# A change to a kernel

A Trainium2 kernel in raw Bass. Each change is traced through the code before it is run; then its result is given, and at the end why.

## The inputs

The reference program's inputs, by name, type and shape:

~~~text
x: float32 [4, 1024, 256]
ctx_1024: float32 [4, 77, 256]
mask_Bx1xSxS2_if1: int32 [4, 1, 1024, 77]
L0_attn_Wq: float32 [256, 256]
L0_attn_Wk: float32 [256, 256]
L0_attn_Wv: float32 [256, 256]
L0_attn_Wf1: float32 [256, 16]
L0_attn_Wf2: float32 [16, 256]
L0_attn_Wg: float32 [256, 16]
L0_attn_Wo1: float32 [256, 16]
L0_attn_Wo2: float32 [16, 256]
L0_attn_ln_w: float32 [256]
L0_attn_Wout: float32 [256, 256]
L0_xattn_Wq: float32 [256, 256]
L0_xattn_Wk: float32 [256, 256]
L0_xattn_Wv: float32 [256, 256]
L0_xattn_Wo: float32 [256, 256]
L0_xattn_bo: float32 [256]
L0_ffn_centroids: float32 [8, 256]
L0_ffn_routing_bias: float32 [8]
L0_ffn_Wfc_r: float32 [8, 1024, 256]
L0_ffn_Wproj_r: float32 [8, 256, 1024]
L0_ffn_Wfc_sh: float32 [2, 1024, 256]
L0_ffn_Wproj_sh: float32 [2, 256, 1024]
~~~

## The kernel

This version passes the check below. Parts that the changes do not touch are left out, as marked.

~~~python
from contextlib import ExitStack
import concourse.bass as bass
from concourse import mybir
F32 = mybir.dt.float32
I32 = mybir.dt.int32
ALU = mybir.AluOpType
ACT = mybir.ActivationFunctionType
AX = mybir.AxisListType
B, N, D = 4, 1024, 256
H, HD = 16, 16
SK = 77
NSH, NR, F = 2, 8, 1024
NE = NSH + NR
P = 128
KC = D // P
FG = F // P
W = B * P
TILES = N // P
QH = 4
HV, HC = 8, 4
CH = 2
NV = 2 * CH
NCH = 32
SB = CH * NCH
NSB = N // SB
R = P // SB
Q = P // NCH
O_FIRST = (3 * N - N) // 3
KEEP = O_FIRST // SB
FIRST_BOUND = O_FIRST // P
RING = 4
EH = HD + NV
QK = 2
MAX_PASSES = W // P
LN_EPS = 1e-5
NORM_EPS = 1e-12
# ... lines 37 to 43 stand in the diff
LAY_KEPT = LAY + 2 * CH
KC_SLOTS = W_COL, K_COL, V_COL, E_COL, XK_COL = range(5)
EXPERTS = range(NE)
LATE = NE - 5
STEP = 8
ROUTE = 25
def decoder_layer(nc, x, xT, ctxT, mask, wkv, wqr, wf1, wf2, wg, wo1, wo2, ln_w, wout,
                  cqT, ckT, cvT, coT, cbo, centT, rbias, wfcT, wpT, out):
    with ExitStack() as ctx:
        def sb(name, shape, dt=F32):
            return ctx.enter_context(nc.sbuf_tensor(name, shape, dt))
        def sem(name):
# ... lines 56 to 68 stand in the diff
        low_rank = sb("low_rank", [4 * HD + 1, D])
        w_f2, w_o2, c_bo = low_rank[0:HD], low_rank[2 * HD:3 * HD], low_rank[4 * HD:4 * HD + 1]
# ... lines 71 to 98 left out
        o_rows = sb("o_rows", [P, B, D])
        rt = sb("rt", [P, B, 2 * NR])
# ... lines 101 to 113 stand in the diff
        fc = sb("fc", [P, 2, KC, F])
# ... lines 115 to 125 stand in the diff
        xf1T = sb("xf1T", [HD, P])
        graw = sb("graw", [P, H])
# ... lines 128 to 144 left out
        SE = sb("SE", [P, RING, HV, EH])
        oprod = sb("oprod", [P, 2, CH, HV, EH])
# ... lines 147 to 171 stand in the diff
        LN_GATE, LN_1, LN_2, LN_3 = range(4)
        xT_v = xT.rearrange("b (c p) t -> p c b t", p=P)
# ... lines 174 to 193 left out
        def _(sp):
# ... lines 195 to 224 left out
            def period(p, m=None, f=None, load=None, bound=False, stored=None, ahead=R, stores=(None,) * R):
                def xt(j):
                    if j < ahead:
                        load_xt(p * R + (j + 2))
                def used(tile, i):
                    if tile is not None:
                        next_expert(tile, i)
                def outputs(j):
                    if stores[j] is not None:
                        store_o(stores[j])
                xt(0)
                used(f, LATE)
                if load is not None:
                    next_tile(load)
                used(f, LATE + 1)
                if not bound:
                    xt(1)
                used(f, LATE + 2)
                outputs(0)
                used(f, LATE + 3)
                used(f, LATE + 4)
                used(m, 0)
                if bound:
                    xt(1)
                used(m, 1)
                used(m, 2)
                if f is not None:
                    store_tile(f)
                used(m, 3)
                if bound:
                    if stored is not None:
                        store_tile(stored)
                    for e in EXPERTS[4:8]:
                        used(m, e)
                outputs(1)
                if not bound:
                    used(m, 4)
                elif m < TILES - 1:
                    used(m, 8)
                    used(m, 9)
# ... lines 265 to 272 left out
            sp.dma_start(hT[:, 2].rearrange("p (c n) -> p c n", c=KC), chunked(ckT)).then_inc(ctx_in, 16)
            sp.dma_start(hT[:, 3].rearrange("p (c n) -> p c n", c=KC), chunked(cvT)).then_inc(ctx_in, 16)
            load_xt(1)
            load_tile(0)
            for dst, src in ((c_q[:, :, :], cqT), (c_o[:, :, :], coT), (cent[:, :, 0], centT), (cent[:, :, 1], centT), (w_o1[:, :, :], wo1), (w_out[:, :, :], wout)):
                sp.dma_start(dst, chunked(src)).then_inc(xattn_w_in, 16)
            sp.dma_start(w_o2, wo2).then_inc(xattn_w_in, 16)
            sp.dma_start(c_bo, row(cbo)).then_inc(xattn_w_in, 16)
            sp.dma_start(r_bias[:, 1], row(rbias)).then_inc(xattn_w_in, 16)
# ... lines 282 to 289 stand in the diff
            period(6, 5, load=6, bound=True, stores=(12, 13))
            period(7, 6, load=7, bound=True, stored=5, ahead=0, stores=(14, 15))
            period(8, 7, bound=True, stored=6, ahead=0)
            store_tile(7)
            sp.wait_ge(out_stored, 16 * TILES + 1)
        @block.tensor
        def _(pe):
            mm = nc.tensor.matmul
# ... lines 298 to 352 left out
            def scores(m):
                for b in range(B):
                    for two in range(2):
                        if b:
                            pe.wait_ge(sc_sb, m * (2 * B) + (2 * b + two - 1))
                        for half in range(2):
                            for j in range(2):
                                rows = slice(QK * HD * (2 * two + j), QK * HD * (2 * two + j + 1))
# ... lines 361 to 370 left out
            def weigh_values(m, b):
                pe.wait_ge(eT_sb, m * (4 * B) + (4 * b + 4))
                for h in range(H):
                    rows = slice(h % 8 // 2 * 2 * HD, (h % 8 // 2 + 1) * 2 * HD)
# ... lines 375 to 403 left out
            def shared(m, e, between=lambda: None):
                par = e % 2
# ... lines 406 to 423 left out
                if e == 0:
                    pe.wait_ge(acc_sb, m * 2 + 1)
# ... lines 426 to 429 left out
                    ins = down(g)
                ins.then_inc(expert_used[par], 1)
# ... lines 432 to 476 stand in the diff
                    i = mm(ps[:, ACC + b // 2, (b % 2) * D:(b % 2 + 1) * D], twice[:, :], x2f[:, b], start=False, stop=b % 2 == 1)
                i.then_inc(acc_ps, 1)
# ... lines 479 to 488 stand in the diff
                    if q < preps:
                        prepare(p * R + (q // CH + 1), q % CH)
                def banks_read(q):
                    done = p * Q + (min(q, preps - 1) + CH + 1)
                    pe.wait_ge(kv_sb, min(done, NSB * CH) if isinstance(p, int) else done)
                def start():
                    if bound:
                        pe.wait_ge(gate_sb, m - FIRST_BOUND + 1)
# ... lines 497 to 524 left out
                if m is not None:
                    router(m)
                    shared(m, 0, lambda: places(m))
                    if bound and preps == Q:
                        pe.wait_ge(rt_sb, m + 1)
# ... lines 530 to 533 left out
                if upcoming is not None and not bound:
                    banks_read(3)
                    gate_rows(upcoming - FIRST_BOUND)
# ... lines 537 to 546 stand in the diff
                prepare(0, i)
            pe.wait_ge(ctx_in, 6 * 16)
            for half in range(KC):
# ... lines 550 to 552 left out
                i.then_inc(ctx_k_ps, 1)
            for b in range(B):
# ... lines 555 to 557 left out
                i.then_inc(ctx_v_ps, 1)
            pe.wait_ge(xattn_w_in, 10 * 16)
# ... lines 560 to 566 stand in the diff
            period(6, 5, bound=True, upcoming=6)
            period(7, 6, bound=True, preps=CH, upcoming=7)
            period(8, 7, bound=True, preps=0)
        @block.scalar
        def _(act):
            fn = nc.scalar.activation
# ... lines 573 to 616 left out
            def turn_weights(m, b):
                for q in range(H // QH):
                    act.wait_ge(eT_ps, m * (4 * B) + (4 * b + q + 1))
                    fn(eT[0:SK, q * QH:(q + 1) * QH].rearrange("k h g -> k (h g)"), ps[0:SK, TURNED[q], :], ACT.Copy
                       ).then_inc(eT_sb, 1)
            def weighed(m):
                for c in range(KC):
                    act.wait_ge(attT_ps, m * 2 + (c + 1))
                    fn(xtf[:, c], ps[:, WEIGHED[c], :], ACT.Copy).then_inc(attT_sb, 1)
            def router(m):
                out_of_banks(x2T, x2T_ps, x2T_sb, m)
# ... lines 628 to 639 stand in the diff
                    fn(hT[:, g % 4], ps[:, UP + g % 2, :], ACT.Gelu).then_inc(sh_gelu, 1)
                    if g == 3:
                        between()
# ... lines 643 to 701 stand in the diff
            def period(p, m=None, f=None, bound=False, preps=Q, upcoming=None):
                def prep(q):
                    if q < preps:
                        prepare(p * R + (q // CH + 1), q % CH)
                def start():
                    prep(0)
                    prep(1)
                    if bound:
                        project_rows(m - FIRST_BOUND)
                def attend():
                    if m is not None:
                        queries(m)
                        scores(m)
                def weigh():
                    if bound and upcoming is not None:
                        gate_rows(upcoming - FIRST_BOUND)
                    if m is not None:
                        exponentials(m, 0)
                        for b in range(B):
                            if b + 1 < B:
                                exponentials(m, b + 1)
                            turn_weights(m, b)
                        weighed(m)
                    if not bound:
                        prep(2)
                        prep(3)
                last_experts(f, (start, attend, weigh, lambda: None, lambda: None))
                if m is not None:
                    router(m)
                    shared(m, 0, lambda: weights(m))
                    if bound:
                        prep(2)
                        prep(3)
                    shared(m, 1)
                if upcoming is not None and not bound:
# ... lines 737 to 748 stand in the diff
            act.wait_ge(xattn_w_in, 10 * 16)
# ... lines 750 to 756 stand in the diff
            period(6, 5, bound=True, upcoming=6)
            period(7, 6, bound=True, preps=CH, upcoming=7)
            period(8, 7, bound=True, preps=0)
        @block.gpsimd
        def _(pool):
            tt = nc.gpsimd.tensor_tensor
            def rsqrt(kind, n):
                pool.wait_ge(ln_mv[kind], n * B + B)
# ... lines 765 to 770 stand in the diff
                kept = prep_of(sb_at) == PREP_KEPT
# ... lines 772 to 821 left out
            def prepare(sb_at, i, op):
# ... lines 823 to 829 stand in the diff
                    pool.wait_ge(step_done, base + (c * STEP + 4))
# ... lines 831 to 837 stand in the diff
                    tt(terms[:, :, :, NV], SE[:, (c - 1) % RING, :, 0:HD],
# ... lines 839 to 847 stand in the diff
                        for i, op in ops[n * len(ops) // left:(n + 1) * len(ops) // left]:
                            prepare(sb_at + 1, i, op)
            consts = 0
            def const(ins):
                nonlocal consts
                consts += 1
                ins.then_inc(pool_set, 1)
            def ordered():
                pool.wait_ge(pool_set, consts)
            memset, select = nc.gpsimd.memset, nc.gpsimd.affine_select
            for dst, value in ((ident[:, :], 0.0), (twice[:, :], 0.0), (before[:, :], 1.0), (ones[:, :], 1.0), (head_mask[:, :], 1.0),
# ... lines 859 to 865 stand in the diff
            const(select(out=ident[:, :], in_=ident[:, :], compare_op=ALU.not_equal, fill=1.0, base=0, pattern=[[-1, P]],
# ... lines 867 to 876 left out
            select(out=head_mask[:, :], in_=head_mask[:, :], compare_op=ALU.is_ge, fill=0.0, base=HD - 1, pattern=[[HD, 8]],
                   channel_multiplier=-1).then_inc(pool_const, 1)
# ... lines 879 to 898 stand in the diff
            red = nc.vector.tensor_reduce
            def due(t, first, count, at_once=1):
                return [i for i in range(count) if first + i // at_once == t]
            def layer_norm(t, at, kind, n, src, dst, ready=None):
                if t == at:
                    if ready is not None:
                        dve.wait_ge(*ready)
                    for b in range(B):
                        nc.vector.bn_stats(stats[:, b], src[:, b]).then_inc(ln_stats[kind], 1)
                    dve.wait_ge(ln_stats[kind], n * B + B)
                    dve.sem_inc(ln_seen[kind], 1)
                    for b in range(B):
                        nc.vector.bn_aggr(mv[:, b], stats[:, b]).then_inc(ln_mv[kind], 1)
                if t == at + 1:
                    dve.wait_ge(ln_rstd[kind], n * 2 + 2)
                    for b in range(B):
                        nc.vector.tensor_scalar(dst[:, b], src[:, b], mv[:, b, 0:1], rstd[:, b:b + 1], ALU.subtract, ALU.mult
                                                ).then_inc(ln_out[kind], 1)
# ... lines 917 to 934 left out
            def minima(t, m, at):
# ... lines 936 to 944 left out
            def shares(t, m, b, at):
# ... lines 946 to 952 left out
            def routing(m, part):
                raw_s, biased = rt[:, :, 0:NR], rt[:, :, NR:2 * NR]
                wide = lambda i: rone[:, i].unsqueeze(2).to_broadcast([P, B, NR])
                index = index8[:, :].unsqueeze(1).to_broadcast([P, B, NR])
                first_hot, second_hot = rbuf[:, 2], rbuf[:, 6]
                ts, copy = nc.vector.tensor_scalar, nc.vector.tensor_copy
                n = ROUTE_PARTS[part]
                def then(ins):
                    nonlocal n
                    n += 1
                    ins.then_inc(route, 1)
                def after():
                    dve.wait_ge(route, m * ROUTE + n)
# ... lines 966 to 988 left out
                if part == 4:
                    after()
                    tt(chosen[:, 0:B], first_hot, second_hot, ALU.add).then_inc(picked, 1)
                    then(tt(rbuf[:, 7], first_hot, second_hot, ALU.subtract))
                    after()
                    then(tt(rbuf[:, 7], rbuf[:, 7], raw_s, ALU.mult))
# ... lines 995 to 1026 stand in the diff
                if bound:
                    n = m - FIRST_BOUND
# ... lines 1029 to 1035 left out
                add_banks(t, at["resid"], x1[:, :, :], (wo_ps, m + 1), resid)
                layer_norm(t, at[LN_2], LN_2, m, x1[:, :, :], x2[:, :, :], (resid, m * 2 + 2))
# ... lines 1038 to 1045 stand in the diff
                    wide = src.unsqueeze(3).to_broadcast([P, src.shape[1], H, 2])
                    nc.vector.transpose(dst.rearrange("p n d -> p d n"), wide).then_inc(block_laid, 1)
                def by_d(src):
                    return src.rearrange("p (h d) -> p d h", h=H)
                dve.wait_ge(prep_pool, prep_before(sb_at + 1) if isinstance(sb_at, int) else sb_at * PREP + PREP)
                if later(sb_at):
                    dve.wait_ge(decayed, sb_at * NCH)
# ... lines 1053 to 1070 left out
            def steps(sb_at, keep, after=lambda t: None):
                base = sb_at * (NCH * STEP) + 2
# ... lines 1073 to 1112 left out
            def last_outputs(sb_at):
                n = sb_at - KEEP
                outputs(sb_at, NCH - 1)
                dve.wait_ge(o_sums, n * NCH + NCH)
                dve.wait_ge(o_stored, n * (CH * B * 16) + 1)
                for i in range(CH):
                    ins = nc.vector.transpose(otm[:, i].rearrange("p h a v -> p v (h a)"), osum[:, :, i].rearrange("p n v -> p v n"))
                ins.then_inc(o_ready, 1)
            def period(p, m=None, f=None, bound=False, keep=False):
                at = BOUND_AT if bound else FREE_AT
                def after(t):
# ... lines 1124 to 1129 stand in the diff
                    kept = keep and sb_at >= KEEP
                    steps(sb_at, kept, lambda t: after(j * SB + t))
                    if not isinstance(p, int) or sb_at + 1 < NSB:
                        lay_out(sb_at + 1)
                    if kept:
                        last_outputs(sb_at)
            for h in range(2):
                nc.vector.memset(SE[:, RING - 1, h * HC:(h + 1) * HC, 0:HD], 0.0).then_inc(step_done, 1)
# ... lines 1138 to 1143 left out
            for c in range(KC):
                dve.wait_ge(ctx_k_ps, c + 1)
                tt(keys[:, c], ps[:, UP + c, 0:B * SK].rearrange("p (b k) -> p b k", b=B).unsqueeze(2).to_broadcast([P, B, QK, SK]),
                   pair_mask[:, :].unsqueeze(1).unsqueeze(3).to_broadcast([P, B, QK, SK]), ALU.mult).then_inc(ctx_done, 1)
            for b in range(B):
                dve.wait_ge(ctx_v_ps, b // 2 * 2 + 2)
                for odd in range(2):
                    nc.vector.tensor_copy(
                        vals[:, b].rearrange("k (h o) d -> k o h d", o=2)[:, odd, :, odd * HD:(odd + 1) * HD],
                        ps[0:SK, ACC + b // 2, (b % 2) * D:(b % 2 + 1) * D].rearrange("k (h o d) -> k o h d", o=2, d=HD)[:, odd]
# ... lines 1154 to 1160 stand in the diff
            period(6, 5, bound=True, keep=True)
# ... lines 1162 to 1174 stand in the diff
           L0_ffn_Wproj_sh):
# ... lines 1176 to 1192 left out
    args = [nc.dram_tensor(k, a.shape, mybir.dt.from_np(a.dtype), kind="ExternalInput").ap() for k, a in arrays.items()]
    args.append(nc.dram_tensor("out_0", (TILES, P, B, D), F32, kind="ExternalOutput").ap())
    decoder_layer(nc, *args)
    r = run(nc, [arrays], core_ids=[0])
    rows = r.results[0]["out_0"].transpose(2, 0, 1, 3).reshape(B, N, D)
    return rows[:, np.argsort(order)]
~~~

## The check

Each version is built for the chip and then run in the instruction-level simulator with its race detector on. The run must end, and the outputs must be finite and agree with the reference within bounds. A version can fail by a data race, a semaphore race, a deadlock, NaN or inf, wrong values, a read of memory that it has not written, or a refusal by the build. The simulator fills memory that was never written with NaN and refuses most reads of bytes that still belong to an earlier tile.

## Change 1, to the kernel above

~~~diff
--- before.py
+++ after.py
@@ -37,7 +37,9 @@
 QSCALE = HD ** -0.5
 MASKED = 1e9 * QSCALE
 HUGE = 3e38
-FAR = 4096.0
+MAX_ALL = 2 * W // P + NR - 1
+REGION = MAX_ALL + 2
+MOVES = 2 * B
 PREP, PREP_KEPT = 42, 58
 PREP_FROM = 5
 LAY = CH + 2 * NV + 1
@@ -56,13 +58,12 @@
             return ctx.enter_context(nc.semaphore(name))
         ident, twice = sb("ident", [P, P]), sb("twice", [P, P])
         before, ones = sb("before", [P, P]), sb("ones", [P, P])
-        slots = sb("slots", [P, W + P])
         head_mask = sb("head_mask", [P, 8])
         pair_mask = sb("pair_mask", [P, QK])
         neg_half, neg_one, ln_eps = sb("neg_half", [P, H]), sb("neg_one", [P, H]), sb("ln_eps", [P, B])
         index8 = sb("index8", [P, NR])
-        pass_at = sb("pass_at", [1, MAX_PASSES])
-        lower = sb("lower", [1, NR + 1, NR])
+        pass_at = sb("pass_at", [P, MAX_PASSES])
+        lower = sb("lower", [P, NR + 1, NR])
         w_kv = sb("w_kv", [P, KC, 2 * D])
         w_q = sb("w_q", [P, KC, D])
         w_f1 = sb("w_f1", [P, KC, HD])
@@ -101,13 +102,17 @@
         rbuf = sb("rbuf", [P, 8, B, NR])
         rone = sb("rone", [P, 8, B])
         chosen = sb("chosen", [P, B + 1, NR])
-        w_tok = sb("w_tok", [P, B, NR])
-        neg_slot = sb("neg_slot", [P, B, NR])
-        over = sb("over", [1, NR, MAX_PASSES])
-        passes = sb("passes", [1, NR])
-        lterm = sb("lterm", [1, NR + 1, NR])
-        first_pass = sb("first_pass", [1, NR + 1])
+        w_tok = sb("w_tok", [P, 2, 2, B])
+        place = sb("place", [P, 2, B, NR])
+        over = sb("over", [P, NR, MAX_PASSES])
+        passes = sb("passes", [P, NR])
+        lterm = sb("lterm", [P, NR + 1, NR])
+        first_pass = sb("first_pass", [P, NR + 1])
+        first_row = sb("first_row", [P, NR])
+        row_of = sb("row_of", [P, 2, B])
+        rows = sb("rows", [P, 2, 2, B], I32)
         pass_base = sb("pass_base", [1, 1])
+        edges = sb("edges", [1, NR + 1])
         bounds = sb("bounds", [1, NR + 1], I32)
         x2f = sb("x2f", [P, B, D])
         x2T = xtf
@@ -115,11 +120,10 @@
         pj = sb("pj", [P, 2, FG, D])
         hT = sb("hT", [P, FG // 2, W])
         hR = hT[:, 0:2].rearrange("p a (g n) -> p (a g) n", n=P)
-        sel = sb("sel", [P, 2, B, P])
-        sel_w = sb("sel_w", [P, B, P])
-        selT = sb("selT", [P, B, P])
+        xg_rows = sb("xg_rows", [P, D])
         xg = sb("xg", [P, KC, P])
-        y = xg[:, :, :].rearrange("p c n -> p (c n)")
+        y = sb("y", [P, D])
+        y_back = sb("y_back", [P, 2, B, D])
         y_out = sb("y_out", [P, B, D])
         tiny = sb("tiny", [1, 1])
         xtp = sb("xtp", [P, KC, B, SB])
@@ -147,25 +151,29 @@
         osum = sb("osum", [P, NCH, CH, HV])
         otm = sb("otm", [P, CH, H, 2, HV])
         ps = ctx.enter_context(nc.psum_tensor("ps", [P, 8, 512], F32))
+        in_rows = [nc.dram_tensor(f"in_rows{i}", (REGION * P, D), F32, kind="Internal").ap() for i in range(2)]
+        out_rows = [nc.dram_tensor(f"out_rows{i}", (REGION * P, D), F32, kind="Internal").ap() for i in range(2)]
         ACC, UP, GATHER, A0, A1, PRE = 0, 2, 4, 5, 6, 7
         TURNED = UP, UP + 1, A0, A1
         WEIGHED = GATHER, PRE
         (attn_w_in, xattn_w_in, ctx_in, xt_in, expert_in0, expert_in1, tile_in, mask_in, o_stored, out_stored,
          pool_set, pool_const, dve_const, ctx_k_ps, ctx_v_ps, ctx_done, prep_a_ps, prep_b_ps, xf1_sb, fq_sb,
-         kv_sb, sum_seen, prep_pool, block_laid, block_seen, v_placed, step_done, decayed, o_terms, o_sums, o_ready,
-         cap_half, cap_done, x1T_ps, x1T_sb, q_ps, q_sb, sc_ps, sc_sb, capped, min_done, exp_done, eT_ps, eT_sb,
-         rden_done, shares_done, attT_ps, attT_sb, wo_ps, resid, x2T_ps, x2f_sb, x2T_sb, rt_ps, rt_sb, route,
-         w_done, picked, pos_ps, bounds_done, bounds_seen_pe, bounds_seen_act, gx_ps, gx_sb, xo1_ps, xo1_sb, gate_ps,
-         gate_sb, gated, wout_scaled, gT_ps, gT_sb, wout_ps, x_plus, sh_ps, sh_gelu, expert_used0, expert_used1, acc_ps,
-         acc_sb, warm, far_first, far_next, sel_first, sel_next, selw_done, gather_ps, xg_sb, up_ps, gelu_done, selT_ps, selT_sb, y_ps, y_sb) = map(sem, """
-            attn_w_in xattn_w_in ctx_in xt_in expert_in0 expert_in1 tile_in mask_in o_stored out_stored pool_set
-            pool_const dve_const ctx_k_ps ctx_v_ps ctx_done prep_a_ps prep_b_ps xf1_sb fq_sb kv_sb sum_seen
-            prep_pool block_laid block_seen v_placed step_done decayed o_terms o_sums o_ready cap_half cap_done x1T_ps
-            x1T_sb q_ps q_sb sc_ps sc_sb capped min_done exp_done eT_ps eT_sb rden_done shares_done attT_ps
-            attT_sb wo_ps resid x2T_ps x2f_sb x2T_sb rt_ps rt_sb route w_done picked pos_ps bounds_done bounds_seen_pe
-            bounds_seen_act gx_ps gx_sb xo1_ps xo1_sb gate_ps gate_sb gated wout_scaled gT_ps gT_sb wout_ps x_plus sh_ps
-            sh_gelu expert_used0 expert_used1 acc_ps acc_sb warm far_first far_next sel_first sel_next selw_done gather_ps xg_sb up_ps
-            gelu_done selT_ps selT_sb y_ps y_sb""".split())
+         kv_sb, sum_seen, prep_pool, block_laid, v_placed, step_done, decayed, o_terms, o_sums, o_ready,
+         cap_half, cap_done, x1T_ps, x1T_sb, q_ps, q_sb, sc_ps, sc_sb, capped, min_done, exp_done, eT_ps,
+         eT_sb, rden_done, shares_done, attT_ps, attT_sb, wo_ps, resid, x2T_ps, x2f_sb, x2T_sb, rt_ps, rt_sb,
+         route, w_done, picked, pos_ps, bounds_done, bounds_seen_pe, bounds_seen_act, gx_ps, gx_sb, xo1_ps,
+         xo1_sb, gate_ps, gate_sb, gated, wout_scaled, gT_ps, gT_sb, wout_ps, x_plus, sh_ps, sh_gelu,
+         expert_used0, expert_used1, acc_ps, acc_sb, warm, rows_done, scattered, xg_in, turn_ps, xg_sb, up_ps,
+         gelu_done, y_ps, y_sb, y_stored, y_complete, gathered, combined, rows_zeroed) = map(sem, """
+            attn_w_in xattn_w_in ctx_in xt_in expert_in0 expert_in1 tile_in mask_in o_stored out_stored
+            pool_set pool_const dve_const ctx_k_ps ctx_v_ps ctx_done prep_a_ps prep_b_ps xf1_sb fq_sb kv_sb
+            sum_seen prep_pool block_laid v_placed step_done decayed o_terms o_sums o_ready cap_half
+            cap_done x1T_ps x1T_sb q_ps q_sb sc_ps sc_sb capped min_done exp_done eT_ps eT_sb rden_done
+            shares_done attT_ps attT_sb wo_ps resid x2T_ps x2f_sb x2T_sb rt_ps rt_sb route w_done picked
+            pos_ps bounds_done bounds_seen_pe bounds_seen_act gx_ps gx_sb xo1_ps xo1_sb gate_ps gate_sb
+            gated wout_scaled gT_ps gT_sb wout_ps x_plus sh_ps sh_gelu expert_used0 expert_used1 acc_ps
+            acc_sb warm rows_done scattered xg_in turn_ps xg_sb up_ps gelu_done y_ps y_sb y_stored
+            y_complete gathered combined rows_zeroed""".split())
         expert_in, expert_used = (expert_in0, expert_in1), (expert_used0, expert_used1)
         ln_stats, ln_seen, ln_mv, ln_rstd, ln_out = ([sem(f"{what}{kind}") for kind in range(4)] for what in
                                                      ("stats", "stats_seen", "mv", "rstd", "norm"))
@@ -282,8 +290,12 @@
             sp.dma_start(lnw[:, :], ln_w.rearrange("(c p) -> p c", p=P), allow_slow_non_contiguous=True).then_inc(xattn_w_in, 16)
             load_expert(0)
             load_expert(1)
+            sp.wait_ge(pool_const, 1)
+            for dst in (*in_rows, *out_rows):
+                sp.dma_start(dst.rearrange("(p r) d -> p r d", p=P), o_rows[:, 0:1].to_broadcast([P, REGION, D])
+                             ).then_inc(rows_zeroed, 16)
             period(0, 0, load=1)
-            with sp.Fori(1, FIRST_BOUND - 1) as p:
+            for p in range(1, FIRST_BOUND - 1):
                 period(p, p, p - 1, load=p + 1)
             period(4, 4, 3, load=5)
             period(5, None, 4, stores=(10, 11))
@@ -432,45 +444,41 @@
             def load_bounds(m, experts):
                 pe.wait_ge(bounds_done, m + 1)
                 pe.sem_inc(bounds_seen_pe, 1)
-                edges = [pe.value_load(bounds[0:1, e - NSH:e - NSH + 1], min_val=0, max_val=TILES * NR * MAX_PASSES)
+                edges = [pe.value_load(bounds[0:1, e - NSH:e - NSH + 1], min_val=0, max_val=TILES * MAX_ALL)
                          for e in (*experts, experts[-1] + 1)]
                 return dict(zip(experts, zip(edges, edges[1:])))
+            def turn_rows():
+                for c in range(KC):
+                    i = nc.tensor.transpose(ps[:, UP, c * P:(c + 1) * P], xg_rows[:, c * P:(c + 1) * P], ident[:, :])
+                i.then_inc(turn_ps, 1)
+            def first_rows(m, lo):
+                pe.wait_ge(xg_in, (lo + (2 * m + 1)) * 16)
+                turn_rows()
             def routed(m, e, lo, hi):
                 par = e % 2
                 pe.wait_ge(expert_in[par], m * (16 * NE) + 32 * (e // 2 + 1))
-                pe.wait_ge(sel_first, m * NR + (e - NSH + 1))
                 with pe.If(lo < hi), pe.Fori(lo, hi) as n:
-                    pe.wait_ge(sel_next, n + 1)
-                    for c in range(KC):
-                        for b in range(B):
-                            i = mm(ps[:, GATHER, c * P:(c + 1) * P], x2f[:, b, c * P:(c + 1) * P], sel[:, par, b],
-                                   start=b == 0, stop=b == B - 1)
-                    i.then_inc(gather_ps, 1)
-                    pe.wait_ge(selw_done, n * B + B)
-                    for b in range(B):
-                        i = nc.tensor.transpose(ps[:, PRE, b * P:(b + 1) * P], sel_w[:, b], ident[:, :])
-                    i.then_inc(selT_ps, 1)
-                    pe.wait_ge(xg_sb, n + 1)
+                    pe.wait_ge(xg_sb, n + (m + 1))
                     for g in range(FG):
+                        if g == FG // 2:
+                            pe.wait_ge(y_sb, n + 1)
                         for c in range(KC):
                             i = mm(ps[:, UP + g // 4, g % 4 * P:(g % 4 + 1) * P], fc[:, par, c, g * P:(g + 1) * P], xg[:, c],
                                    start=c == 0, stop=c == KC - 1)
                         if g % 4 == 3:
                             i.then_inc(up_ps, 1)
-                    for c in range(KC):
-                        for g in range(FG):
-                            if c == 0 and g % 4 == 0:
-                                pe.wait_ge(gelu_done, n * 2 + (g // 4 + 1))
-                            i = mm(ps[:, UP + c, 0:P], hR[:, g], pj[:, par, g, c * P:(c + 1) * P],
-                                   start=g == 0, stop=g == FG - 1)
-                        i.then_inc(y_ps, 1)
-                    pe.wait_ge(selT_sb, n + 1)
-                    for c in range(KC):
-                        pe.wait_ge(y_sb, n * KC + (c + 1))
-                        for b in range(B):
-                            at = (b % 2) * D + c * P
-                            mm(ps[:, ACC + b // 2, at:at + P], selT[:, b], y[:, c * P:(c + 1) * P], start=False, stop=False)
+                    pe.wait_ge(gelu_done, n * 2 + 1)
+                    pe.wait_ge(xg_in, (n + (2 * m + 2)) * 16)
+                    turn_rows()
+                    pe.wait_ge(gelu_done, n * 2 + 2)
+                    for g in range(FG):
+                        i = mm(ps[:, UP + 1, 0:D], hR[:, g], pj[:, par, g], start=g == 0, stop=g == FG - 1)
+                    i.then_inc(y_ps, 1)
+                pe.wait_ge(y_ps, hi + 1)
                 pe.sem_inc(expert_used[par], 1)
+            def drained(m, hi):
+                pe.wait_ge(xg_sb, hi + (m + 1))
+                pe.wait_ge(y_sb, hi + 1)
             def residual(m):
                 pe.wait_ge(x2f_sb, m + 1)
                 for b in range(B):
@@ -479,10 +487,13 @@
             def last_experts(f, between):
                 bounds_of = load_bounds(f, EXPERTS[LATE:]) if f is not None else {}
                 for e, part in zip(EXPERTS[LATE:], between):
+                    if f is not None and e > LATE:
+                        drained(f, bounds_of[e][0])
                     part()
                     if f is not None:
                         routed(f, e, *bounds_of[e])
                 if f is not None:
+                    drained(f, bounds_of[NE - 1][1])
                     residual(f)
             def period(p, m=None, f=None, bound=False, preps=Q, upcoming=None):
                 def prep(q):
@@ -537,10 +548,13 @@
                 if m is not None:
                     own = EXPERTS[NSH:] if bound else EXPERTS[NSH:LATE]
                     bounds_of = load_bounds(m, own)
+                    first_rows(m, bounds_of[NSH][0])
                     for e in own:
                         routed(m, e, *bounds_of[e])
                 if bound:
+                    drained(m, bounds_of[NE - 1][1])
                     residual(m)
+            pe.sem_inc(y_ps, 1)
             pe.wait_ge(pool_const, 1)
             pe.wait_ge(attn_w_in, 5 * 16)
             for i in range(CH):
@@ -560,7 +574,7 @@
             pe.wait_ge(ctx_done, KC + 2 * B)
             period(0, 0)
             pe.wait_ge(wout_scaled, KC)
-            with pe.Fori(1, FIRST_BOUND - 1) as p:
+            for p in range(1, FIRST_BOUND - 1):
                 period(p, p, p - 1)
             period(4, 4, 3)
             period(5, None, 4, upcoming=5)
@@ -628,12 +642,14 @@
                 act.wait_ge(rt_ps, m + 1)
                 fn(rt[:, :, :].rearrange("g b e -> g (b e)"), ps[:, A0, 0:B * 2 * NR], ACT.Sigmoid).then_inc(rt_sb, 1)
                 act.wait_ge(ln_out[LN_2], m * B + B)
+                if m:
+                    act.wait_ge(scattered, m * (MOVES * 16))
                 fn(x2f[:, :, :].rearrange("g b d -> g (b d)"), x2[:, :, :].rearrange("g b d -> g (b d)"), ACT.Copy
                    ).then_inc(x2f_sb, 1)
             def weights(m):
                 act.wait_ge(route, m * ROUTE + 14)
-                fn(rone[:, 5], rone[:, 4], ACT.Sigmoid).then_inc(w_done, 1)
-                fn(rone[:, 6], rone[:, 4], ACT.Sigmoid, scale=-1.0).then_inc(w_done, 1)
+                fn(w_tok[:, m % 2, 0], rone[:, 4], ACT.Sigmoid).then_inc(w_done, 1)
+                fn(w_tok[:, m % 2, 1], rone[:, 4], ACT.Sigmoid, scale=-1.0).then_inc(w_done, 1)
             def shared(m, e, between=lambda: None):
                 for g in range(FG):
                     act.wait_ge(sh_ps, m * (2 * FG) + (e * FG + g + 1))
@@ -643,59 +659,54 @@
             def load_bounds(m, experts):
                 act.wait_ge(bounds_done, m + 1)
                 act.sem_inc(bounds_seen_act, 1)
-                edges = [act.value_load(bounds[0:1, e - NSH:e - NSH + 1], min_val=0, max_val=TILES * NR * MAX_PASSES)
-                         for e in (*experts, experts[-1] + 1)]
-                return dict(zip(experts, zip(edges, edges[1:])))
-            def select(e, at, far, far_count, done):
-                for b in range(B):
-                    fn(sel[:, e % 2, b], slots[:, at], ACT.Abs, bias=neg_slot[:, b, e - NSH:e - NSH + 1]).then_inc(far, 1)
-                act.wait_ge(far, far_count)
-                fn(sel[:, e % 2], sel[:, e % 2], ACT.Relu, scale=-1.0, bias=1.0).then_inc(done, 1)
-            def select_first(m, e, n):
-                count = m * NR + (e - NSH)
-                act.wait_ge(sel_first, count)
-                act.wait_ge(sel_next, n + 1)
-                select(e, slice(0, P), far_first, count * B + B, sel_first)
+                edges = [act.value_load(bounds[0:1, e - NSH:e - NSH + 1], min_val=0, max_val=TILES * MAX_ALL)
+                         for e in (NSH, *experts, experts[-1] + 1)]
+                return edges[0], dict(zip(experts, zip(edges[1:], edges[2:])))
+            def load_rows(m, at):
+                act.dma_start(xg_rows[:, :], in_rows[m % 2][bass.ds(at * P, P)]).then_inc(xg_in, 16)
+            def rows_turned(m, n):
+                act.wait_ge(turn_ps, n)
+                fn(xg[:, :, :].rearrange("p c n -> p (c n)"), ps[:, UP, 0:KC * P], ACT.Copy).then_inc(xg_sb, 1)
+            def first_rows(m, lo):
+                act.wait_ge(scattered, (m + 1) * (MOVES * 16))
+                act.dma_start(xg_rows[:, :], in_rows[m % 2][0:P]).then_inc(xg_in, 16)
+                rows_turned(m, lo + (m + 1))
+                act.dma_start(xg_rows[:, :], in_rows[m % 2][P:2 * P]).then_inc(xg_in, 16)
             def routed_experts(m, experts, before=()):
-                bounds_of = load_bounds(m, experts)
-                select_first(m, experts[0], bounds_of[experts[0]][0])
+                base, bounds_of = load_bounds(m, experts)
+                if experts[0] == NSH:
+                    first_rows(m, base)
                 for i, e in enumerate(experts):
-                    if e + 1 in experts:
-                        select_first(m, e + 1, bounds_of[e][0])
                     if i < len(before):
                         before[i]()
-                    routed(m, e, *bounds_of[e])
-            def routed(m, e, lo, hi):
-                r = e - NSH
-                act.wait_ge(sel_first, m * NR + (r + 1))
+                    routed(m, e, base, *bounds_of[e])
+                return bounds_of[experts[-1]][1]
+            def routed(m, e, base, lo, hi):
                 fn(tiny[:, :], tiny[:, :], ACT.Gelu).then_inc(warm, 1)
                 with act.If(lo < hi), act.Fori(lo, hi) as n:
-                    following = nc.s_assert_within(n + 1 - lo, 1, MAX_PASSES, skip_runtime_bounds_check_because=
-                                                   "a pass is counted for each 128 of the tile's 512 tokens at most")
-                    act.wait_ge(sel_next, n + 1)
-                    for b in range(B):
-                        fn(sel_w[:, b], sel[:, e % 2, b], ACT.Relu, scale=w_tok[:, b, r:r + 1]).then_inc(selw_done, 1)
-                    act.wait_ge(gather_ps, n + 1)
-                    fn(xg[:, :, :].rearrange("p c n -> p (c n)"), ps[:, GATHER, 0:KC * P], ACT.Copy).then_inc(xg_sb, 1)
-                    act.wait_ge(selT_ps, n + 1)
-                    fn(selT[:, :, :].rearrange("p b n -> p (b n)"), ps[:, PRE, :], ACT.Copy).then_inc(selT_sb, 1)
+                    at = nc.s_assert_within(n - base, 0, MAX_ALL - 1, skip_runtime_bounds_check_because=
+                                            "the tile's 1024 rows make no more passes than that")
                     for k in range(2):
                         act.wait_ge(up_ps, n * 2 + (k + 1))
                         fn(hT[:, k], ps[:, UP + k, :], ACT.Gelu
                            ).then_inc(gelu_done, 1)
-                    select(e, bass.ds(following * P, P), far_next, n * B + B, sel_next)
-                    for c in range(KC):
-                        act.wait_ge(y_ps, n * KC + (c + 1))
-                        fn(y[:, c * P:(c + 1) * P], ps[:, UP + c, 0:P], ACT.Copy).then_inc(y_sb, 1)
-            def sums(m):
+                    rows_turned(m, n + (m + 2))
+                    load_rows(m, at + 2)
+                    act.wait_ge(y_ps, n + 2)
+                    act.wait_ge(y_stored, n * 16 + 1)
+                    fn(y[:, :], ps[:, UP + 1, 0:D], ACT.Copy).then_inc(y_sb, 1)
+                    act.wait_ge(y_sb, n + 2)
+                    act.dma_start(out_rows[m % 2][bass.ds(at * P, P)], y[:, :]).then_inc(y_stored, 16)
+            def sums(m, hi):
                 act.wait_ge(acc_ps, m + 1)
                 act.wait_ge(out_stored, m * 16 + 1)
                 for a in range(2):
                     fn(halves(y_out[:, :, :])[:, a], ps[:, ACC + a, :], ACT.Copy).then_inc(acc_sb, 1)
+                act.wait_ge(y_stored, hi * 16 + 1)
+                act.sem_inc(y_complete, 1)
             def last_experts(f, between):
                 if f is not None:
-                    routed_experts(f, EXPERTS[LATE:], between)
-                    sums(f)
+                    sums(f, routed_experts(f, EXPERTS[LATE:], between))
                 else:
                     for part in between:
                         part()
@@ -737,12 +748,13 @@
                     gate_rows(upcoming - FIRST_BOUND)
                 if m is not None:
                     own = EXPERTS[NSH:] if bound else EXPERTS[NSH:LATE]
-                    routed_experts(m, own)
+                    hi = routed_experts(m, own)
                 if bound:
-                    sums(m)
+                    sums(m, hi)
             act.sem_inc(sh_gelu, 2)
             act.sem_inc(acc_sb, 1)
-            act.sem_inc(sel_next, 1)
+            act.sem_inc(y_sb, 1)
+            act.sem_inc(y_stored, 1)
             for i in range(CH):
                 prepare(0, i)
             act.wait_ge(pool_const, 1)
@@ -750,7 +762,7 @@
             for c in range(KC):
                 fn(w_out[:, c], w_out[:, c], ACT.Copy, scale=lnw[:, c:c + 1]).then_inc(wout_scaled, 1)
             period(0, 0)
-            with act.Fori(1, FIRST_BOUND - 1) as p:
+            for p in range(1, FIRST_BOUND - 1):
                 period(p, p, p - 1)
             period(4, 4, 3)
             period(5, None, 4, upcoming=5)
@@ -765,6 +777,23 @@
                 tt(rstd[:, :], mv[:, :, 1], ln_eps[:, 0:B], ALU.add).then_inc(ln_rstd[kind], 1)
                 pool.wait_ge(ln_rstd[kind], n * 2 + 1)
                 tt(rstd[:, :], rstd[:, :], neg_half[:, 0:B], ALU.pow).then_inc(ln_rstd[kind], 1)
+            def scatter(m, i):
+                k, b = divmod(i, B)
+                if i == 0:
+                    pool.wait_ge(rows_zeroed, 4 * 16)
+                    pool.wait_ge(rows_done, m + 1)
+                    pool.wait_ge(x2f_sb, m + 1)
+                nc.gpsimd.indirect_dma_start(in_rows[m % 2], bass.IndirectOffsetOnAxis(ap=rows[:, m % 2, k, b:b + 1], axis=0),
+                                             x2f[:, b], None).then_inc(scattered, 16)
+            def gather(m, i):
+                k, b = divmod(i, B)
+                if i == 0:
+                    pool.wait_ge(y_complete, m + 1)
+                    if m:
+                        pool.wait_ge(combined, m * MOVES)
+                nc.gpsimd.indirect_dma_start(y_back[:, k, b], None, out_rows[m % 2],
+                                             bass.IndirectOffsetOnAxis(ap=rows[:, m % 2, k, b:b + 1], axis=0)
+                                             ).then_inc(gathered, 16)
             heads = lambda a: a.rearrange("p c (h d) -> p c h d", h=H)
             by_head = lambda a: a.unsqueeze(3).to_broadcast([P, a.shape[1], H, HD])
             def preparations(sb_at):
@@ -823,7 +852,7 @@
                 if i:
                     pool.wait_ge(prep_pool, prep_before(sb_at) + i)
                 op().then_inc(prep_pool, 1)
-            def steps(sb_at, keep, following=True, norms=()):
+            def steps(sb_at, keep, following=True, jobs=()):
                 ops = list(enumerate(preparations(sb_at + 1))) if following else []
                 base = sb_at * (NCH * STEP) + 2
                 def output_terms(c):
@@ -831,7 +860,6 @@
                     tt(oprod[:, c % 2], SE[:, (c - 1) % RING].unsqueeze(1).to_broadcast([P, CH, HV, EH]),
                        rec_q[:, c].unsqueeze(2).to_broadcast([P, CH, HV, EH]), ALU.mult).then_inc(o_terms, 1)
                 pool.wait_ge(block_laid, laid_before(sb_at + 1))
-                pool.sem_inc(block_seen, 1)
                 for c in range(NCH):
                     at = base + c * STEP
                     pool.wait_ge(step_done, at + 2)
@@ -839,9 +867,9 @@
                        rec_g[:, c].unsqueeze(1).to_broadcast([P, HV, HD]), ALU.mult).then_inc(decayed, 1)
                     if keep:
                         output_terms(c)
-                    for t, kind, n in norms:
-                        if t // CH == c:
-                            rsqrt(kind, n)
+                    for at_t, job in jobs:
+                        if at_t // CH == c:
+                            job()
                     if c >= PREP_FROM:
                         pool.wait_ge(step_done, at + 6)
                         n, left = c - PREP_FROM, NCH - PREP_FROM
@@ -859,7 +887,7 @@
                                (lower[:, :, :], 1.0), (neg_half[:, :], -0.5), (neg_one[:, :], -1.0), (ln_eps[:, :], LN_EPS),
                                (o_rows[:, :, :], 0.0), (r_bias[:, 0], 0.0), (chosen[:, B], 0.0), (tiny[:, :], 0.0), (osum[:, :, :, :], 0.0), (coef[:, :, :, :], 0.0)):
                 const(memset(dst, value))
-            for dst, step, n, base in ((index8[:, :], 1, NR, -NR), (slots[:, :], 1, W + P, 0), (pass_at[:, :], P, MAX_PASSES, 0)):
+            for dst, step, n, base in ((index8[:, :], 1, NR, -NR), (pass_at[:, :], P, MAX_PASSES, 0)):
                 const(nc.gpsimd.iota(dst, pattern=[[step, n]], base=base, channel_multiplier=0,
                                      allow_small_or_imprecise_dtypes=True))
             ordered()
@@ -879,20 +907,39 @@
             pool.wait_ge(pool_set, consts)
             for i, op in enumerate(preparations(0)):
                 prepare(0, i, op)
-            def period(p, at, norms, keep=False):
+            def period(p, m=None, f=None, bound=False, keep=False):
+                at = BOUND_AT if bound else FREE_AT
+                jobs = []
+                if bound:
+                    jobs.append((at[LN_GATE] + 1, lambda: rsqrt(LN_GATE, m - FIRST_BOUND)))
+                if m is not None:
+                    jobs += [(at[LN_1] + 1, lambda: rsqrt(LN_1, m)), (at[LN_2] + 1, lambda: rsqrt(LN_2, m))]
+                    jobs += [(at["scatter"] + i * CH, lambda i=i: scatter(m, i)) for i in range(MOVES)]
+                if f is not None:
+                    jobs += [(at["gather"] + i * CH, lambda i=i: gather(f, i)) for i in range(MOVES)]
+                    jobs.append((at[LN_3] + 1, lambda: rsqrt(LN_3, f)))
                 for j in range(R):
                     sb_at = p * R + j
-                    steps(sb_at, keep and sb_at >= KEEP, not isinstance(p, int) or sb_at + 1 < NSB,
-                          [(at[kind] + 1 - j * SB, kind, n) for kind, n in norms if j == (at[kind] + 1) // SB])
-            period(0, FREE_AT, ((LN_1, 0), (LN_2, 0)))
-            with pool.Fori(1, FIRST_BOUND - 1) as p:
-                period(p, FREE_AT, ((LN_1, p), (LN_2, p), (LN_3, p - 1)))
-            period(4, FREE_AT, ((LN_1, 4), (LN_2, 4), (LN_3, 3)))
-            period(5, FREE_AT, ((LN_3, 4),), True)
-            period(6, BOUND_AT, ((LN_GATE, 0), (LN_1, 5), (LN_2, 5)), True)
-            period(7, BOUND_AT, ((LN_GATE, 1), (LN_1, 6), (LN_2, 6), (LN_3, 5)), True)
-            for kind, n in (LN_GATE, 2), (LN_1, 7), (LN_2, 7), (LN_3, 6), (LN_3, 7):
-                rsqrt(kind, n)
+                    steps(sb_at, keep and sb_at >= KEEP, sb_at + 1 < NSB,
+                          [(t - j * SB, job) for t, job in jobs if t // SB == j])
+            period(0, 0)
+            for p in range(1, FIRST_BOUND - 1):
+                period(p, p, p - 1)
+            period(4, 4, 3)
+            period(5, None, 4, keep=True)
+            period(6, 5, bound=True, keep=True)
+            period(7, 6, 5, bound=True, keep=True)
+            rsqrt(LN_GATE, 2)
+            rsqrt(LN_1, 7)
+            for i in range(MOVES):
+                gather(6, i)
+            rsqrt(LN_3, 6)
+            rsqrt(LN_2, 7)
+            for i in range(MOVES):
+                scatter(7, i)
+            for i in range(MOVES):
+                gather(7, i)
+            rsqrt(LN_3, 7)
         @block.vector
         def _(dve):
             tt = nc.vector.tensor_tensor
@@ -995,32 +1042,31 @@
                     after()
                     then(red(rone[:, 4], rbuf[:, 7], AX.X, ALU.add))
                 if part == 5:
-                    dve.wait_ge(picked, m + 1)
-                    then(ts(neg_slot[:, :, :], chosen[:, 0:B], FAR, -FAR, ALU.mult, ALU.add))
-                    after()
                     dve.wait_ge(pos_ps, m + 1)
-                    then(tt(neg_slot[:, :, :], neg_slot[:, :, :], ps[:, GATHER, 0:B * NR].rearrange("g (b e) -> g b e", b=B),
-                            ALU.subtract))
-                    total = ps[0:1, GATHER, B * NR:B * NR + NR].unsqueeze(2).to_broadcast([1, NR, MAX_PASSES])
-                    then(tt(over[:, :, :], total, pass_at[:, :].unsqueeze(1).to_broadcast([1, NR, MAX_PASSES]), ALU.is_gt))
+                    total = ps[:, GATHER, B * NR:B * NR + NR].unsqueeze(2).to_broadcast([P, NR, MAX_PASSES])
+                    then(tt(over[:, :, :], total, pass_at[:, :].unsqueeze(1).to_broadcast([P, NR, MAX_PASSES]), ALU.is_gt))
                     after()
                     then(red(passes[:, :], over[:, :, :], AX.X, ALU.add))
                     after()
-                    then(tt(lterm[:, :, :], lower[:, :, :], passes[:, :].unsqueeze(1).to_broadcast([1, NR + 1, NR]), ALU.mult))
+                    then(tt(lterm[:, :, :], lower[:, :, :], passes[:, :].unsqueeze(1).to_broadcast([P, NR + 1, NR]), ALU.mult))
                     after()
                     then(red(first_pass[:, :], lterm[:, :, :], AX.X, ALU.add))
                     after()
-                    then(tt(first_pass[:, :], first_pass[:, :], pass_base[:, :].to_broadcast([1, NR + 1]), ALU.add))
-                    after()
-                    then(copy(pass_base[:, :], first_pass[:, NR:NR + 1]))
+                    then(ts(first_row[:, :], first_pass[:, 0:NR], float(P), None, ALU.mult))
+                    then(tt(edges[:, :], first_pass[0:1, :], pass_base[:, :].to_broadcast([1, NR + 1]), ALU.add))
+                    after()
+                    then(tt(rbuf[:, 0], ps[:, GATHER, 0:B * NR].rearrange("g (b e) -> g b e", b=B),
+                            first_row[:, :].unsqueeze(1).to_broadcast([P, B, NR]), ALU.add))
+                    copy(bounds[:, :], edges[:, :]).then_inc(bounds_done, 1)
+                    then(copy(pass_base[:, :], edges[:, NR:NR + 1]))
                 if part == 6:
-                    dve.wait_ge(w_done, m * 2 + 2)
-                    then(tt(rbuf[:, 0], first_hot, wide(5), ALU.mult))
-                    then(tt(rbuf[:, 1], second_hot, wide(6), ALU.mult))
-                    after()
-                    then(tt(w_tok[:, :, :], rbuf[:, 0], rbuf[:, 1], ALU.add))
-                    after()
-                    copy(bounds[:, :], first_pass[:, :]).then_inc(bounds_done, 1)
+                    after()
+                    then(tt(place[:, 0], first_hot, rbuf[:, 0], ALU.mult))
+                    then(tt(place[:, 1], second_hot, rbuf[:, 0], ALU.mult))
+                    after()
+                    then(red(row_of[:, :, :], place[:, :, :, :], AX.X, ALU.add))
+                    after()
+                    copy(rows[:, m % 2], row_of[:, :, :]).then_inc(rows_done, 1)
                 assert n == ROUTE_PARTS[part + 1]
             def attention_after(t, m, bound, at):
                 caps(t, m)
@@ -1038,8 +1084,19 @@
                 for part, lag in enumerate(ROUTE_LAGS):
                     if t == at["routing"] + lag:
                         routing(m, part)
+            def combine(t, m, at):
+                if t == at:
+                    dve.wait_ge(acc_sb, m * 2 + 3)
+                    dve.wait_ge(w_done, m * 2 + 2)
+                    for k in range(2):
+                        dve.wait_ge(gathered, m * (MOVES * 16) + (k + 1) * (B * 16))
+                        for b in range(B):
+                            if k:
+                                dve.wait_ge(combined, m * MOVES + b + 1)
+                            nc.vector.scalar_tensor_tensor(y_out[:, b], y_back[:, k, b], w_tok[:, m % 2, k, b:b + 1], y_out[:, b],
+                                                           ALU.mult, ALU.add).then_inc(combined, 1)
             def last_norm(t, m, at):
-                layer_norm(t, at, LN_3, m, y_out[:, :, :], y_out[:, :, :], (acc_sb, m * 2 + 3))
+                layer_norm(t, at, LN_3, m, y_out[:, :, :], y_out[:, :, :], (combined, m * MOVES + MOVES))
             def lay_out(sb_at):
                 kept = isinstance(sb_at, int) and sb_at >= KEEP
                 def across(dst, src):
@@ -1124,6 +1181,7 @@
                     if m is not None:
                         attention_after(t, m, bound, at)
                     if f is not None:
+                        combine(t, f, at["combine"])
                         last_norm(t, f, at[LN_3])
                 for j in range(R):
                     sb_at = p * R + j
@@ -1154,7 +1212,7 @@
                     ).then_inc(ctx_done, 1)
             lay_out(0)
             period(0, 0)
-            with dve.Fori(1, FIRST_BOUND - 1) as p:
+            for p in range(1, FIRST_BOUND - 1):
                 period(p, p, p - 1)
             period(4, 4, 3)
             period(5, None, 4, keep=True)
@@ -1162,13 +1220,15 @@
             period(7, 6, 5, bound=True, keep=True)
             for t in range(P):
                 attention_after(t, 7, True, BOUND_AT)
+                combine(t, 6, BOUND_AT["combine"])
                 last_norm(t, 6, BOUND_AT[LN_3])
             for t in range(2):
+                combine(t, 7, 0)
                 last_norm(t, 7, 0)
 ROUTE_PARTS = 0, 1, 5, 7, 11, 14, 22, ROUTE
 ROUTE_LAGS = 0, 0, 1, 1, 2, 16, 17
-FREE_AT = {1: 1, "minima": 33, "shares": (42, 44, 46, 49), "resid": 73, 2: 73, "routing": 84, 3: 105}
-BOUND_AT = {"gated": 3, 0: 3, "x_plus": 9, 1: 9, "minima": 17, "shares": (24, 26, 28, 31), "resid": 41, 2: 41, "routing": 52, 3: 87}
+FREE_AT = {1: 1, "minima": 33, "shares": (42, 44, 46, 49), "resid": 73, 2: 73, "routing": 84, "gather": 86, "scatter": 104, "combine": 106, 3: 107}
+BOUND_AT = {"gated": 3, 0: 3, "x_plus": 9, 1: 9, "minima": 17, "shares": (24, 26, 28, 31), "resid": 41, 2: 41, "routing": 52, "gather": 14, "scatter": 72, "combine": 34, 3: 35}
 def kernel(x, ctx_1024, mask_Bx1xSxS2_if1, L0_attn_Wq, L0_attn_Wk, L0_attn_Wv, L0_attn_Wf1, L0_attn_Wf2, L0_attn_Wg,
            L0_attn_Wo1, L0_attn_Wo2, L0_attn_ln_w, L0_attn_Wout, L0_xattn_Wq, L0_xattn_Wk, L0_xattn_Wv, L0_xattn_Wo,
            L0_xattn_bo, L0_ffn_centroids, L0_ffn_routing_bias, L0_ffn_Wfc_r, L0_ffn_Wproj_r, L0_ffn_Wfc_sh,
~~~

### Trace

1. The hunks in diff order.
 - Constants: `MAX_ALL` = 2\*512//128+8-1 = 15, `REGION` = 17, `MOVES` = 8.
 - Tiles: `slots`, `neg_slot`, `sel`, `sel_w`, `selT` go. `xg_rows`, `y`, `y_back`, `place`, `first_row`, `row_of`, `rows`, `edges` arrive, and the pass tables widen to P partitions.
 - DRAM: `in_rows` and `out_rows`, two of each. New semaphores: `rows_done`, `scattered`, `xg_in`, `turn_ps`, `y_stored`, `y_complete`, `gathered`, `combined`, `rows_zeroed`.
 - SP: zero fill, and the loop unrolled.
 - PE: `turn_rows`, `first_rows`, `drained`, new `routed`; banks UP and UP+1.
 - ACT: row loads, row stores, `y_complete`.
 - Pool: `scatter`, `gather`, and a job list.
 - DVE: routing parts 5 and 6, `combine`, new times.

2. Zero fill. SP waits `pool_const` 1, then sends `o_rows[:, 0:1].to_broadcast([P, REGION, D])` four times. `(p r)` gives 128\*17 = `REGION * P` rows, so the shapes agree. The memset of `o_rows` precedes the `ordered()` wait on Pool, ahead of `pool_const`. `scatter` waits `rows_zeroed` 4\*16 = 64, the full total. Padding rows are therefore finite. Closed.

3. Routing counts. Part 5 runs from 14: `over` 15, `passes` 16, `lterm` 17, `first_pass` 18, `first_row` 19, `edges` 20, `rbuf` 21, `pass_base` 22. Part 6: two `place` writes and `row_of` reach 25. Both match `ROUTE_PARTS`. The matmul producing the total on all 128 partitions is left out, as is the select on `lower`; neither can be judged. Row index: at most 15 passes, so the largest row is below 15\*128. The prefetch `at + 2` is at most 16, and block 16 ends at 17\*128. In bounds.

4. Pass pipeline. With tile 0 and lo=0, PE waits `xg_in` 16 and turns into UP. ACT waits `turn_ps` 1, copies to `xg` (`xg_sb` 1), and loads the second block. Pass 0: PE waits `xg_sb` 1, then `y_sb` 1 (seeded) before UP+1. After `gelu_done` 1 it waits `xg_in` 32 and turns into UP. ACT waits `turn_ps` 2 = n+m+2. The down product goes to UP+1 after `gelu_done` 2; `y_ps` becomes 2 with its seed, meeting `n + 2`. `y_stored` n\*16+1 holds the single `y` until the prior store lands. Middle pass n=5 of tile 0: `xg_sb` 6, `y_sb` 6, `xg_in` 112, all reached by pass 4. For tile 1 starting at lo: loads so far number lo+2, so `(lo + 3) * 16` is the full total. No count is short.

5. Last load of a tile. Pass hi-1 issues `load_rows(m, at + 2)`, which nobody turns. Is its write to `xg_rows` complete before the next tile's `act.dma_start(xg_rows[:, :], in_rows[m % 2][0:P])`? In `first_rows` ACT waits only `scattered` for the new tile. `sums` waits `y_stored`; `drained` waits `xg_sb` and `y_sb`; none waits on that load's `xg_in`. The later PE wait counts both loads together and comes after the second was issued. The Trainium skill on DMA states that DMAs through the same engine or queue are not ordered in completion. The two writes of `xg_rows` have no wait on `xg_in` between them. Whether this is a data hazard remains open, at tile 1's `first_rows` earliest.

6. Scatter. Eight indirect writes go to `in_rows[m % 2]` without waits between them. Row numbers are distinct, since positions are unique within an expert and `first_row` separates experts. ACT reads after the full (m+1)\*128. `x2f` is rewritten only after `scattered` reaches m\*128. Real bytes do not overlap; whether the detector looks at the rows or at the whole region is not shown.

7. Gather. Pool jobs `at["gather"] + i * CH` issue eight DMAs, each `).then_inc(gathered, 16)`, with no wait on `gathered` between them. i=0..3 fill k=0, i=4..7 fill k=1. DVE waits `m * (MOVES * 16) + (k + 1) * (B * 16)`: for tile 0, 64 and then 128. Can the 64 be met by anything but the first four? After all eight issue, 48 from i=0..2, part from i=3, and some engine completions from i=4..7 can sum to 64. The skill on DMA says precisely this: with two in flight on one semaphore a wait may pass through the later one's early engine increments, and it advises a semaphore per in-flight slot. The 128 wait is a true total, but k=0 reads `y_back[:, 0, b]` before it.

8. Does something else hold k=1 back? `gather` at i==0 waits `y_complete` and, for m>0, `combined`; at i=4 there is no wait. The jobs stand two steps apart (86 to 100), which is time spacing through `step_done`, not completion. DVE reaches `combine` at 106, after all have been issued, and step 86's job is not tied to a landing. The tail `for i in range(MOVES): gather(6, i)` issues them with no spacing at all. The partial wait is therefore ambiguous.

9. Combine itself. `acc_sb` m\*2+3 covers the seed and two copies. k=1 waits `combined` m\*8+b+1, so the in-place add is ordered. `w_tok` has two slots; slot m%2 is rewritten only by tile m+2, whose `route` count comes from DVE after `combine(m)`. `last_norm` waits m\*8+8. Closed.

10. Deadlock. In period 1 Pool at 86 waits `y_complete` 1, which needs ACT's late experts of tile 0. Those need attention up to `shares`, the last at 49, and `prep(2)`, `prep(3)`; all lie before 86. `scatter` at 104 needs `rows_done` from 84+17 = 101. LN_3 at 107 needs its rsqrt at 108, after gathers. Bound: rows at 52+17 = 69, scatter 72. In the tail Pool gathers 6 and takes LN_3 before LN_2, as DVE does (35, then 41). No cycle is seen.

11. Space. Gone: `slots` 2560, `sel` 4096, `sel_w` and `selT` 2048 each, `neg_slot` 128, 10880 bytes. New: `xg_rows` 1024, `y` 1024, `y_back` 8192, 10240, plus a few hundred bytes of small tiles. Nearly neutral.

12. Weighing. Arithmetic, counts and slot order hold. One place leans on queue order that the skill denies, the partial wait on `gathered`; the abandoned prefetch into `xg_rows` remains open. The first is met earlier: `combine(0)` stands at step 106 of period 1, while ACT's `first_rows(1)` waits for scatters issued from 104 to 118. A detector that treats one queue as ordered would accept both, which leaves room for a pass. The forecast is a semaphore race on `gathered`, with the `xg_rows` data race second.

Verdict before the run: it fails with a semaphore race (chance of passing: 36 in 100).

### Result

The version failed with a semaphore race.

~~~text
SemaphoreRace: DVE (I-21401) waits for semaphore $191 gathered >= 64, which can be met by Pool (I-15587) (incremented it to 16), Pool (I-15595) (incremented it to 32), Pool (I-15605) (incremented it to 48), Pool (I-15615) (incremented it to 64) and also by Pool (I-15623) (incremented it to 80), Pool (I-15633) (incremented it to 96), Pool (I-15641) (incremented it to 112), Pool (I-15651) (incremented it to 128): on hardware the wait may pass after either.
~~~

## Trying a fix

Steps 7 and 8 found this fault: $191 `gathered >= 64` is the k=0 wait of `combine`, and Pool's eight gathers raise it to 128. The full 128 must precede both k. Step 5's prefetch into `xg_rows` looks like the same kind of slip and gets a wait on `xg_in`.

~~~diff
--- before.py
+++ after.py
@@ -670,4 +670,6 @@
             def first_rows(m, lo):
                 act.wait_ge(scattered, (m + 1) * (MOVES * 16))
+                if m:
+                    act.wait_ge(xg_in, (lo + 2 * m) * 16)
                 act.dma_start(xg_rows[:, :], in_rows[m % 2][0:P]).then_inc(xg_in, 16)
                 rows_turned(m, lo + (m + 1))
@@ -1089,6 +1091,6 @@
                     dve.wait_ge(acc_sb, m * 2 + 3)
                     dve.wait_ge(w_done, m * 2 + 2)
+                    dve.wait_ge(gathered, (m + 1) * (MOVES * 16))
                     for k in range(2):
-                        dve.wait_ge(gathered, m * (MOVES * 16) + (k + 1) * (B * 16))
                         for b in range(B):
                             if k:
~~~

Eight gathers give the full 128 per tile, and the next tile's first gather waits on `combined`, so no later increment can fill the count. Each tile issues two loads plus one per pass, so `(lo + 2 * m) * 16` covers the last prefetch before `xg_rows` is loaded again. Neither wait needs work that comes after it, and no space is added. What remains is a hidden fault, such as the scatters' unordered writes or a left-out line. A pass is more likely than not. Chance of passing: 72 in 100.

The patched version passed the check.

The pass confirms that `(m + 1) * (MOVES * 16)` cures the race on `gathered`; the patched version was not run on a chip. The first half of `combine` no longer overlaps the last four gathers. The added wait on `xg_in` was not tested alone. "The same kind of slip" is inexact: the prefetch lacked a wait on `xg_in` before `xg_rows` is loaded again, whereas `combine` had a partial one. The last tile's final prefetch still has no printed wait on `xg_in`.

## Why change 1 failed

The rule is in the message and in the Trainium skill's DMA page: while two DMAs that share a semaphore are in flight, of that semaphore's counts only the total of all of them shows that the earlier has landed. Before the change no gather by DMA existed: TensorE added the routed results into `ACC` through `selT`, and DVE read `y_out` after `acc_sb`. By that page `y_back[:, 0, b]` could be read stale on a chip.

The trace in hindsight. The forecast was right. Step 7 decided it, and step 8 confirmed that nothing orders i=4 behind i=3.

Step 5 left the order of two writes of `xg_rows` open. The run before the patch reported only `gathered`, and the patched version adds a wait there, so the runs shown do not settle whether the checker objects to the old lines.

Step 6's doubt about the detector treating the scatters as overlapping is closed for the checker by the pass. The readings of zero fill, pass counts, deadlock and space in steps 2, 4, 10 and 11 fit the pass. Step 3 left the unseen total matmul and `lower` open; the pass raises nothing against them.

To carry over. When several DMAs in flight increment one semaphore, check for each wait the increments that it does not count. Such an increment is safe when it is ordered after the wait, or after the increments that the wait counts. With neither order, a wait for the first half of a batch can be met by increments of the second half.
